# A change to a kernel

A Trainium2 kernel in raw Bass. Each change is traced through the code before it is run; then its result is given, and at the end why.

## The inputs

From the reference program:

~~~python
kernel_name = 'mk_seq_postln_d1_jaxref_r4_6d01df'
~~~

The reference program's inputs, by name, type and shape:

~~~text
L0_attn_x: float32 [16, 512, 256]
L0_attn_Wq: float32 [256, 256]
L0_attn_bq: float32 [256]
L0_attn_Wk: float32 [256, 256]
L0_attn_bk: float32 [256]
L0_attn_Wv: float32 [256, 256]
L0_attn_bv: float32 [256]
L0_attn_Wo: float32 [256, 256]
L0_attn_bo: float32 [256]
L0_ffn_wqkv: float32 [2, 256, 1536]
L0_ffn_q_scale: float32 [2, 64]
L0_ffn_k_scale: float32 [2, 64]
L0_ffn_wo: float32 [2, 512, 256]
L0_ffn_ln_g: float32 [2, 256]
L0_ffn_ln_b: float32 [2, 256]
L0_ffn_w1: float32 [2, 256, 1364]
L0_ffn_b1: float32 [2, 1364]
L0_ffn_w2: float32 [2, 682, 256]
L0_ffn_b2: float32 [2, 256]
~~~

## The kernel

This version passes the check below. Parts that the changes do not touch are left out, as marked.

~~~python
from contextlib import ExitStack
import numpy as np
import concourse.bass as bass
from concourse import mybir
F32 = mybir.dt.float32
F32R = mybir.dt.float32r
BF16 = mybir.dt.bfloat16
ACT = mybir.ActivationFunctionType
ALU = mybir.AluOpType
AX = mybir.AxisListType
P = 128
SEQS, SEQ, CH = 16, 512, 256
TILES = SEQ // P
CT = CH // P
# ... lines 15 to 19 left out
def need(engine, sem, value):
    if not (isinstance(value, int) and value <= 0):
        engine.wait_ge(sem, value)
def lagged(n, u, lag, steps):
    return (n, 0, u - lag) if u >= lag else (n - 1, 1, u - lag + steps)
def exists(n):
    return not isinstance(n, int) or 0 <= n < SEQS
def less_at_of(ready_at, u):
    return [(i, 1) for i in range(4) if u == ready_at[i] + 2] + [(i, 0) for i in range(4) if u == ready_at[i] + 1]
def head_attention(nc, ctx, x_in, w, x_out, consts, W0=None, raw=None):
    ident, identr, half = consts["ident"], consts["identr"], consts["minus_half"]
    minus_identb = consts["minus_identb"]
    def sb(name, shape, dtype=F32):
        return ctx.enter_context(nc.sbuf_tensor("a_" + name, shape, dtype))
    def sem(name):
        return ctx.enter_context(nc.semaphore("a_" + name))
    def bank(name, shape=(P, 512)):
# ... lines 37 to 53 left out
    oT = [sb(f"oT{i}", [P, CT, P]) for i in range(2)]
    resid = [sb(f"r{i}", [P, CH]) for i in range(2)]
    stats, carrier, mv = sb("stats", [P, 6]), sb("carrier", [P, 1]), [sb(f"mv{i}", [P, 2]) for i in range(2)]
    vareps, rstd, shift = ([sb(f"{n}{i}", [P, 1]) for i in range(2)] for n in ("ve", "rs", "sh"))
    normed = [sb(f"n{i}", [P, CH]) for i in range(2)]
    S = bank("S", (P, HEADS, P))
# ... lines 60 to 89 left out
    s_oT = sem("oT")
# ... lines 91 to 100 left out
    READY_AT = tuple(at[1] for at in QK_AT)
# ... lines 102 to 118 left out
    def parts_at(u):
        first = [(i, part) for i in range(4) if u == READY_AT[i] + 1 for part in range(2)]
        last = [(i, 2) for i in range(4) if u == READY_AT[i] + 2]
        return first[:1] + last + first[1:]
# ... lines 123 to 130 left out
    def _(sp):
# ... lines 132 to 134 left out
        def load_rows(n, qt):
            need(sp, s_r, TILES * n + qt - 1)
# ... lines 137 to 150 left out
        sp.dma_start(bo_row[:], w["bo"].unsqueeze(0)).then_inc(s_w, 16)
# ... lines 152 to 183 left out
    def _(pool):
        def sum_heads(n, u):
            U = UNITS * n + u
            e = probs[u % NE]
            need(pool, s_zt, 2 * U)
# ... lines 189 to 191 left out
            need(pool, s_z, U - 3)
            nc.gpsimd.tensor_tensor(z4[u % 4][:], z8[:, 0:4], z8[:, 4:8], ALU.add).then_inc(s_zt, 1)
        def normalise(n, u):
            e = probs[u % NE][:, DVE_HEADS:]
            pool.wait_ge(s_zi, UNITS * n + u + 1)
            nc.gpsimd.tensor_tensor(e, e, zinv[u % 2][:].unsqueeze(1).to_broadcast([P, HEADS - DVE_HEADS, P]),
                                    ALU.mult).then_inc(s_pp, 1)
        def rstd_of(n, qt):
            m = TILES * n + qt
            pool.wait_ge(s_st, 3 * m + 3)
            need(pool, s_n, m - 1)
# ... lines 203 to 218 left out
    def _(act):
        def evacuate_xT(n):
            for ct in range(CT):
                act.wait_ge(s_pt, 8 * n + ct + 1)
                nc.scalar.activation(xT[:, ct], B[ct][:], ACT.Copy).then_inc(s_xT, 1)
# ... lines 224 to 235 left out
        def normalise_rows(nn, qt):
            m = TILES * nn + qt
            act.wait_ge(s_sh, m + 1)
            need(act, s_out[qt % 2], 16 * (2 * nn + qt // 2))
            nc.scalar.activation(normed[qt % 2][:], resid[qt % 2][:], ACT.Identity, bias=shift[qt % 2][:, 0:1],
                                 scale=rstd[qt % 2][:, 0:1]).then_inc(s_n, 1)
        def one(n, par, r):
            for u in units_of(n):
                if exists(n):
                    U = UNITS * n + u
                    need(act, s_av, U - NE + 1)
                    for b in range(4):
                        hs = slice(4 * b, 4 * b + 4)
# ... lines 249 to 256 left out
                if uu % TILES == TILES - 1 and exists(nn):
                    qt = uu // TILES
                    act.wait_ge(s_av, UNITS * nn + uu + 1)
                    need(act, s_Y, TILES * nn + qt - 1)
                    nc.scalar.activation(oT[qt % 2][:], O[:, 0:CT], ACT.Copy).then_inc(s_oT, 1)
# ... lines 262 to 268 left out
    def _(dve):
        def evacuate_v(n, par, j):
            need(dve, s_av, UNITS * (n - 1))
# ... lines 272 to 274 left out
            for e in range(2):
                last = nc.vector.tensor_tensor(
                    v_pad[par][:, 2 * j:2 * j + 2, :, 48 * e:48 * e + HDIM], src[:, :, :, e],
                    bias[:, :, e].unsqueeze(1).to_broadcast([P, 2, HEADS // 2, HDIM]), ALU.add)
# ... lines 279 to 290 left out
        def one(n, par, r):
            for u in units_of(n):
                if exists(n):
                    U = UNITS * n + u
                    dve.wait_ge(s_S, U + 1)
                    need(dve, s_sub, 4 * U - 4)
# ... lines 297 to 301 left out
                if exists(nn):
# ... lines 303 to 306 left out
                    need(dve, s_av, U)
                    no, _, uo = lagged(n, u, 4, UNITS)
                    if uo % TILES == TILES - 1 and exists(no):
                        dve.wait_ge(s_oT, TILES * no + uo // TILES + 1)
                    nc.vector.reciprocal(ZI, Z).then_inc(s_zr, 1)
                if residual_now:
# ... lines 313 to 315 left out
                    need(dve, s_n, TILES * nr + qt - 1)
                    nc.vector.tensor_tensor(resid[qt % 2][:], Y, x_res[qt % 2][:], ALU.add).then_inc(s_r, 1)
                if exists(nn):
                    dve.wait_ge(s_zr, U + 1)
                    need(dve, s_pp, U - 1)
                    nc.vector.tensor_copy(zinv[uu % 2][:], ZI).then_inc(s_zi, 1)
                    e = probs[uu % NE][:, :DVE_HEADS]
                    nc.vector.tensor_tensor(e, e, ZI.unsqueeze(1).to_broadcast([P, DVE_HEADS, P]),
                                            ALU.mult).then_inc(s_p, 1)
                nn, back, uu = lagged(n, u, 8, UNITS)
                if uu % TILES == TILES - 1 and exists(nn):
# ... lines 327 to 329 left out
                    need(dve, s_n, m - 1)
                    nc.vector.tensor_scalar(shift[qt % 2][:], mv[qt % 2][:, 0:1], rstd[qt % 2][:, 0:1], -1.0,
                                            ALU.mult, ALU.mult).then_inc(s_sh, 1)
# ... lines 333 to 350 left out
    def _(pe):
        def piece_free(n, piece):
            if piece < 2:
                need(pe, s_vv, 2 * n - 1 + piece)
# ... lines 355 to 358 left out
        def transpose_x(n):
            for ct in range(CT):
                piece_free(n, ct)
                for t in range(TILES):
                    last = nc.tensor.transpose(B[ct][:, t * P:(t + 1) * P], x_tok[:, t, ct * P:(ct + 1) * P], ident[:])
                last.then_inc(s_pt, 1)
        def project_qk(n, i, k):
# ... lines 366 to 370 left out
            last = nc.tensor.matmul(B[ot][:], (wq, wk)[which][:, k, ot * P:(ot + 1) * P], xT[:, k],
                                    start=(k == 0), stop=(k == CT - 1), skip_group_check=True)
            if k == CT - 1:
                last.then_inc(s_pt, 1)
        def less_part(n, i, part):
            which, ot = divmod(i, CT)
            pe.wait_ge(s_part, part_count(n, i, part))
            nc.tensor.matmul(B[ot][:], minus_identb[:], parts[which][:, part, ot], start=False, stop=True,
                             skip_group_check=True).then_inc(s_less, 1)
        def project_v(n, tile, k):
# ... lines 381 to 383 left out
            last = nc.tensor.matmul(B[j][:, t * CH:(t + 1) * CH], xT[:, k, tile * P:(tile + 1) * P], wv[:, k],
                                    start=(k == 0), stop=(k == CT - 1), skip_group_check=True)
            if t == 1 and k == CT - 1:
                last.then_inc(s_pt, 1)
        def output(n, uu):
            qt = uu // TILES
            m = TILES * n + qt
            pe.wait_ge(s_oT, m + 1)
            nc.tensor.matmul(Y, ones_b[:], bo_rows[:], start=True, stop=False, skip_group_check=True)
            for k in range(CT):
                last = nc.tensor.matmul(Y, oT[qt % 2][:, k], wo[:, k], start=False, stop=(k == CT - 1),
                                        skip_group_check=True)
            last.then_inc(s_Y, 1)
        def scores_bank(n, par, r, u, b):
# ... lines 398 to 403 left out
            need(pe, s_exp, 4 * U - 3 + b)
# ... lines 405 to 410 left out
        def less_max(U, u):
            pe.wait_ge(s_nm, U + 1)
            for b in range(4):
                nc.tensor.matmul(S[:, 4 * b:4 * b + 4], identr[:],
                                 negmax[u % 2][:].unsqueeze(1).to_broadcast([P, 4, P]),
                                 start=False, stop=True, skip_group_check=True).then_inc(s_sub, 1)
        def times_v(nn, uu, pn, part):
            qt, kt = uu // TILES, uu % TILES
            t, e = divmod(part, 2)
            if part == 0:
                if kt == 0:
                    need(pe, s_oT, TILES * nn + qt)
# ... lines 423 to 427 left out
            for g in range(4):
                last = nc.tensor.matmul(
                    O[32 * g:32 * g + 32, t], v_pad[pn][:, kt, 4 * t + g, 32 * e:32 * e + 32],
                    probs[uu % NE][:, JH * t + 2 * g + e], start=(kt == 0 and t == 0 and e == 0),
                    stop=(kt == TILES - 1 and e == 1 and t == 1), tile_position=(0, 32 * g),
                    skip_group_check=True)
            if part == 3:
                last.then_inc(s_av, 1)
        def sum_z(nn, uu):
            U = UNITS * nn + uu
            need(pe, s_zr, U)
            pe.wait_ge(s_zt, 2 * U + 2)
            for j in range(4):
                last = nc.tensor.matmul(Z, ident[:], z4[uu % 4][:, j], start=(j == 0), stop=(j == 3),
                                        skip_group_check=True)
# ... lines 443 to 500 left out
def make_constants(nc, ctx):
    def sb(name, shape, dtype=F32):
        return ctx.enter_context(nc.sbuf_tensor("c_" + name, shape, dtype))
    c = {"ident": sb("ident", [P, P]), "identr": sb("identr", [P, P], F32R),
# ... lines 505 to 507 left out
    with nc.Block() as block:
        @block.gpsimd
        def _(pool):
            nc.gpsimd.memset(c["minus_half"][:], -0.5).then_inc(s_i, 1)
            nc.gpsimd.memset(c["ident"][:], 0.0).then_inc(s_i, 1)
            pool.wait_ge(s_i, 2)
            nc.gpsimd.affine_select(out=c["ident"][:], in_=c["ident"][:], compare_op=ALU.not_equal, fill=1.0, base=0,
                                    pattern=[[-1, P]], channel_multiplier=1).then_inc(s_i, 1)
        @block.vector
        def _(dve):
            dve.wait_ge(s_i, 3)
            nc.vector.tensor_copy(c["identr"][:], c["ident"][:]).then_inc(s_i, 1)
            nc.vector.tensor_copy(c["identb"][:], c["ident"][:]).then_inc(s_i, 1)
            nc.vector.tensor_scalar(c["minus_identb"][:], c["ident"][:], -1.0, None, ALU.mult).then_inc(s_i, 1)
# ... lines 522 to 524 left out
LHEADS, LDIM = 8, 64
INNER = LHEADS * LDIM
HID = int(CH * 4 * 2 / 3)
CHUNKS = -(-HID // P)
HC = -(-HID // CHUNKS)
LAST = HID - (CHUNKS - 1) * HC
ALL_SEQS = LAYERS * SEQS
ALL_TILES = ALL_SEQS * TILES
MASKED = -1e30
PAIRS = INNER // P
IH = INNER // P
def layer_of(n):
    return n // SEQS
def load_layer(nc, ctx, tag):
    def sb(name, shape, dtype=F32):
        return ctx.enter_context(nc.sbuf_tensor(f"w{tag}_" + name, shape, dtype))
    return {"o": sb("o", [P, IH, CH]), "w2": sb("w2", [P, CHUNKS, CH]),
# ... lines 542 to 545 left out
    name, layer = SPLITS[j]
# ... lines 547 to 559 left out
def layers(nc, ctx, x_a, x_b, y_out, w, W, raw, consts):
    ident, half, identb = consts["ident"], consts["minus_half"], consts["identb"]
    def sb(name, shape, dtype=F32):
        return ctx.enter_context(nc.sbuf_tensor("b_" + name, shape, dtype))
    def sem(name):
        return ctx.enter_context(nc.semaphore("b_" + name))
    def bank(name, shape=(P, 512)):
        return ctx.enter_context(nc.psum_tensor("b_" + name, list(shape), F32))
    x_tok = [sb(f"x{i}", [P, TILES, CH]) for i in range(2)]
    x2 = [sb(f"x2{i}", [P, TILES, CH]) for i in range(2)]
    base_tab = sb("base_tab", [P, TILES, 4, LDIM])
    tab = [sb("tab0", [P, TILES, 4, LDIM]), base_tab]
# ... lines 572 to 577 stand in the diff
    w1 = sb("w1", [P, 2, CT, 2 * HID], F32R)
# ... lines 579 to 584 stand in the diff
    ssc = sb("ssc", [P, 2 * LHEADS])
    ln_ss, guess = sb("ln_ss", [P, 2 * LHEADS]), sb("guess", [P, 2 * LHEADS])
    newton, three_halves = sb("newton", [P, 2 * LHEADS]), sb("three_halves", [P, 2 * LHEADS])
    rn = [sb(f"rn{i}", [P, 2 * LHEADS]) for i in range(2)]
    qT = sb("qT", [P, 2, PAIRS, P], F32R)
    kT = sb("kT", [P, 2, PAIRS, 2, P], F32R)
    v = sb("v", [P, TILES, INNER])
    mx = sb("mx", [P, 4])
    nb = [sb(f"nb{i}", [P, 4]) for i in range(2)]
    probs = [sb(f"p{i}", [P, 4, 2 * P]) for i in range(2)]
# ... lines 595 to 601 stand in the diff
    mv, ve, rstd, shift = ([sb(f"{n}{i}", [P, 2]) for i in range(2)] for n in ("mv", "ve", "rstd", "shift"))
    hn = sb("hn", [P, CH])
    hnT = sb("hnT", [P, 2, CT, SEQ], F32R)
    hnT32 = sb("hnT32", [P, CT, P])
    a_sb = [sb(f"a{i}", [P, CHUNKS, 2 * P]) for i in range(2)]
    g_sb = [sb(f"g{i}", [P, CHUNKS, 2 * P]) for i in range(2)]
    xo = [sb(f"xo{i}", [P, 2, CH]) for i in range(2)]
    x0 = [sb(f"x0{i}", [P, 2, CH]) for i in range(2)]
    fstats = sb("fstats", [P, 2, 6])
    fmv, fve, frstd = (sb(n, [P, 2, 2]) for n in ("fmv", "fve", "frstd"))
    y = x0
    X = [bank(f"X{i}") for i in range(3)]
    SB = bank("S", (P, 4, 2 * P))
    M = bank("M")
    F = [bank(f"F{i}", (P, 2, 2 * P)) for i in range(2)]
    s_w = sem("weights")
    s_c = sem("constants")
    s_tab = sem("tables")
    s_x = [sem(f"x_loaded{i}") for i in range(2)]
# ... lines 621 to 626 stand in the diff
    s_high, s_split = sem("weights_high"), sem("weights_split")
    s_q, s_k, s_v = sem("q"), sem("k"), sem("v")
    s_sq = sem("squares")
    s_ve = sem("v_evacuated")
    s_rot = sem("rot_products")
    s_ss = sem("sums_of_squares")
    s_qr = sem("q_rotated")
    s_ks = sem("k_sum")
    s_ls = sem("ln_squares")
    s_gs = sem("norms_guessed")
    s_nw = sem("newton_step")
    s_rn = sem("norms")
    s_kr = sem("k_rotated")
    s_qkT = sem("qkT")
    s_qkTe = sem("qkT_evacuated")
    s_qkTl = sem("qkT_low")
    s_S = sem("scores")
    s_mx = sem("row_max")
    s_nb = sem("exp_bias")
    s_pr = sem("probs")
    s_PT = sem("probs_transposed")
# ... lines 648 to 656 stand in the diff
    s_st = sem("ln_stats")
    s_rs = sem("ln_rstd")
    s_lsh = sem("ln_shift")
    s_hn = sem("ln_normed")
    s_F = sem("F")
    s_Fg = sem("F_gate")
    s_Fa = sem("F_value")
    s_ge = sem("gelu")
    s_um = [sem("gated_first"), sem("gated_second")]
    s_w2 = sem("w2")
    s_xo = sem("xo")
    s_fs = sem("final_stats")
# ... lines 669 to 673 left out
    def split_weights(j):
        dst, cols = (wqkv, 3 * INNER) if SPLITS[j][0] == "wqkv" else (w1, 2 * HID)
        return raw[:, :, 0:cols], dst[:, HIGH], dst[:, LOW]
    def split_at(n, w_):
        return {(0, 2): 1, (SEQS - 1, 2): 2, (SEQS, 3): 3}.get((n, w_)) if isinstance(n, int) else None
# ... lines 679 to 683 left out
    def gated(engine, unit, n, w_, t):
# ... lines 685 to 687 left out
        cols = slice(t * P, (t + 1) * P)
        engine.wait_ge(s_ge, 2 * m + h + 1)
        engine.wait_ge(s_Fa, 3 * (TILES * m + 2 * h + 2))
        unit.tensor_tensor(a_sb[h][0:HC, 0:CHUNKS - 1, cols], a_sb[h][0:HC, 0:CHUNKS - 1, cols],
                           g_sb[h][0:HC, 0:CHUNKS - 1, cols], ALU.mult)
        unit.tensor_tensor(a_sb[h][0:LAST, CHUNKS - 1, cols], a_sb[h][0:LAST, CHUNKS - 1, cols],
                           g_sb[h][0:LAST, CHUNKS - 1, cols], ALU.mult).then_inc(s_um[t], 1)
    def tile_exists(t):
        return not isinstance(t, int) or 0 <= t < ALL_TILES
    def seq_exists(n):
        return not isinstance(n, int) or 0 <= n < ALL_SEQS
    def sequences(engine, one):
# ... lines 700 to 703 left out
        for layer, first, end in ((0, 4, SEQS - 2), (1, SEQS + 2, 2 * SEQS - 2)):
            with engine.Fori(0, (end - first) // 2) as i:
                for j in range(2):
                    one(2 * i + (first + j), j, i + first // 2, lambda d: layer)
# ... lines 708 to 712 left out
    def _(sp):
# ... lines 714 to 720 left out
        H = LDIM // 2
        for layer in range(LAYERS):
# ... lines 723 to 728 left out
        def one(n, par, r, layer):
            for w_ in range(TILES):
                T = TILES * n + w_
                j = {(0, 0): 1, (0, 3): 2, (SEQS - 1, 3): 3}.get((n, w_)) if isinstance(n, int) else None
# ... lines 733 to 736 left out
                if tile_exists(T - 1):
# ... lines 738 to 755 left out
                if w_ == (2 if isinstance(n, int) and n == SEQS + 1 else 1) and seq_exists(n + 1) and seq_exists(n):
                    need(sp, s_x2, TILES * n)
                    if isinstance(n, int) and SEQS <= n + 1 <= SEQS + 2:
# ... lines 759 to 764 left out
                        sp.wait_ge(s_stored[h], 16 * m)
                        sp.dma_start(x0[h][:], x_a[bass.ts(m - SEQS, 1), h * 2 * P:(h + 1) * 2 * P, :]
                                     .rearrange("a (t p) c -> p (a t) c", p=P)).then_inc(s_x0[h], 16)
                if isinstance(n, int) and n == ALL_SEQS + 1 and w_ == 2:
                    break
        sequences(sp, one)
        for h in range(2):
            sp.wait_ge(s_stored[h], 16 * ALL_SEQS)
    @block.gpsimd
    def _(pool):
        def rotate(t):
            pool.wait_ge(s_rot, 2 * t + 1)
# ... lines 777 to 782 stand in the diff
            pool.wait_ge(s_nw, 3 * t + 1)
            nc.gpsimd.tensor_tensor(newton[:], newton[:], ssc[:], ALU.mult).then_inc(s_nw, 1)
            pool.wait_ge(s_nw, 3 * t + 2)
            nc.gpsimd.tensor_tensor(newton[:], newton[:], three_halves[:], ALU.add).then_inc(s_nw, 1)
            pool.wait_ge(s_nw, 3 * t + 3)
            need(pool, s_pr, 2 * t - 2)
# ... lines 789 to 800 stand in the diff
            nc.gpsimd.affine_select(out=mask[i][:, 1 - i], in_=mask[i][:, 1 - i], compare_op=ALU.is_ge, fill=MASKED,
                                    base=0, pattern=[[1, P]], channel_multiplier=-1).then_inc(s_c, 1)
        rotate(0)
        norms(0, 0)
# ... lines 805 to 814 stand in the diff
                    rotate(T + 1)
                if tile_exists(T + 1):
                    norms(T + 1, (w_ + 1) % 2)
                if w_ % 2 == 0:
                    h, d, m = finished_half(n, w_)
                    if seq_exists(m) and layer(-d) == LAYERS - 1:
                        j = 2 * (m - SEQS) + h
                        pool.wait_ge(s_fs, 6 * j + 6)
                        nc.gpsimd.tensor_tensor(frstd[:, :, 0], fve[:, :, 0], half[:, 0:2], ALU.pow).then_inc(s_fr, 1)
                if tile_exists(T - 1):
                    p = (w_ + 1) % 2
                    pool.wait_ge(s_st, 4 * (T - 1) + 4)
                    need(pool, s_hn, T - 2)
                    nc.gpsimd.tensor_tensor(rstd[p][:, 0:1], ve[p][:, 0:1], half[:, 0:1], ALU.pow).then_inc(s_rs, 1)
                if w_ % 2 == 0:
                    gated(pool, nc.gpsimd, n, w_, 1)
                if isinstance(n, int) and n == ALL_SEQS + 1 and w_ == 2:
                    break
# ... lines 833 to 846 stand in the diff
                need(act, s_hnl, T - 2)
                for ct in range(CT):
# ... lines 849 to 855 stand in the diff
            for dst, src in ((hn[:, 0:P], x2[par2][:, w2_, 0:P]), (hn[:, P:CH], hs[:, w2_])):
                last = nc.scalar.activation(dst, src, ACT.Identity, bias=shift[p][:, 0:1], scale=rstd[p][:, 0:1])
            last.then_inc(s_hn, 1)
        def squares(t):
            act.wait_ge(s_q, t + 1)
            need(act, s_ss, 2 * t - 1)
            nc.scalar.activation(sq[:, 0], X[0][:], ACT.Square).then_inc(s_sq, 1)
            act.wait_ge(s_k, t + 1)
            nc.scalar.activation(sq[:, 1], X[1][:], ACT.Square).then_inc(s_sq, 1)
        def guess_norms(t):
            act.wait_ge(s_ss, 2 * t + 2)
            nc.scalar.activation(ln_ss[:], ssc[:], ACT.Ln, scale=-2.0).then_inc(s_ls, 1)
            act.wait_ge(s_ls, t + 1)
            need(act, s_rn, t)
            nc.scalar.activation(guess[:], ln_ss[:], ACT.Exp, scale=-0.5).then_inc(s_gs, 1)
        def evacuate_v(t, w_):
            act.wait_ge(s_v, t + 1)
            need(act, s_AV, t - 2)
            nc.scalar.activation(v[:, w_], X[2][:], ACT.Copy).then_inc(s_ve, 1)
        def gate(T, i, w_, layer):
            c = 3 * (w_ % 2) + i
            rows = HC if c < CHUNKS - 1 else LAST
            act.wait_ge(s_F, 3 * (T - TILES) + i + 1)
            nc.scalar.activation(g_sb[w_ // 2][0:rows, c], F[i % 2][0:rows, 1], ACT.Identity,
                                 bias=W[layer(-1)]["b1"][0:rows, 1, c:c + 1]).then_inc(s_Fg, 1)
        def split_high(j):
            need(act, s_raw, 16 * j)
            if j == 2:
                act.wait_ge(s_v, TILES * SEQS)
            if j == 3:
                act.wait_ge(s_F, 3 * TILES * SEQS)
            src, high, _ = split_weights(j)
# ... lines 888 to 895 stand in the diff
        evacuate_v(0, 0)
        def one(n, par, r, layer):
            for w_ in range(TILES):
                T = TILES * n + w_
                p = w_ % 2
                live, feed = tile_exists(T), seq_exists(n - 1)
                if tile_exists(T - 2):
                    layernorm(T - 2, p, (w_ - 2) % TILES, par if w_ >= 2 else 1 - par)
                if live:
                    act.wait_ge(s_qkT, 2 * T + 1)
                    nc.scalar.activation(qT[:, HIGH], X[0][:].rearrange("p (b q) -> p b q", q=P), ACT.Copy).then_inc(s_qkTe, 1)
                    act.wait_ge(s_qkT, 2 * T + 2)
                    nc.scalar.activation(kT[:, HIGH, :, p], X[1][:].rearrange("p (b q) -> p b q", q=P), ACT.Copy
                                         ).then_inc(s_qkTe, 1)
# ... lines 910 to 919 stand in the diff
                    squares(T + 1)
                if live:
                    act.wait_ge(s_PT, 2 * T + 1)
                    evacuate_PT(w_, 0)
                if w_ % 2 == 0:
                    h, d = (1, 2) if w_ == 0 else (0, 1)
                    m = n - d
                    if seq_exists(m):
                        act.wait_ge(s_Fg, 3 * (TILES * m + 2 * h + 2))
# ... lines 929 to 937 stand in the diff
                    exps(T, w_, 1)
                if tile_exists(T + 1):
                    evacuate_v(T + 1, (w_ + 1) % TILES)
                if feed:
                    gate(T, 2, w_, layer)
                if live:
                    act.wait_ge(s_PT, 2 * T + 2)
                    evacuate_PT(w_, 1)
                if split_at(n, w_) is not None:
                    split_high(split_at(n, w_))
                if isinstance(n, int) and n == ALL_SEQS + 1 and w_ == 2:
                    break
        def keys(w_):
            return slice(0, P) if w_ == 0 else slice(0, 2 * P)
        def exps(T, w_, hf):
            act.wait_ge(s_nb, 2 * T + hf + 1)
            for e in range(2):
                for ps in range(2):
                    i, h = 2 * e + ps, 4 * hf + 2 * ps + e
                    last = nc.scalar.activation(probs[hf][:, i, keys(w_)], SB[:, i, keys(w_)], ACT.Exp,
                                                bias=nb[hf][:, i:i + 1], scale=rn[w_ % 2][:, h:h + 1],
                                                accum_out=rs[w_ % 2][:, h:h + 1])
            last.then_inc(s_pr, 1)
        def evacuate_PT(w_, hf):
            nc.scalar.activation(PT[hf][:, :, keys(w_)], SB[:, :, keys(w_)], ACT.Copy).then_inc(s_PTe, 1)
        sequences(act, one)
    @block.vector
    def _(dve):
        def rot_products(t, w_, layer):
            for i in range(2):
                dve.wait_ge(s_sq, 2 * t + i + 1)
                need(dve, s_qkT, 2 * t - 1 + i)
                src = X[i][:].rearrange("p (h d) -> p h d", d=LDIM)
                rows = tab[layer][:, w_]
                cos = rows[:, 2 * i].unsqueeze(1).to_broadcast([P, LHEADS, LDIM])
                sin = rows[:, 2 * i + 1].unsqueeze(1).to_broadcast([P, LHEADS, LDIM])
                H = LDIM // 2
                nc.vector.tensor_tensor(t1[i][:], src, cos, ALU.mult)
                nc.vector.tensor_tensor(t2[i][:, :, 0:H], src[:, :, H:LDIM], sin[:, :, 0:H], ALU.mult)
                nc.vector.tensor_tensor(t2[i][:, :, H:LDIM], src[:, :, 0:H], sin[:, :, H:LDIM], ALU.mult
                                        ).then_inc(s_rot, 1)
            nc.vector.tensor_reduce(out=ss[:].rearrange("p (a h) -> p a h", a=2), in_=sq[:], axis=AX.X, op=ALU.add
                                    ).then_inc(s_ss, 1)
            dve.wait_ge(s_ss, 2 * t + 1)
            need(dve, s_rn, t)
            nc.vector.tensor_scalar(ssc[:], ss[:], 1e-24, -0.5, ALU.max, ALU.mult).then_inc(s_ss, 1)
        def scale_k(t, p):
            dve.wait_ge(s_rn, t + 1)
            nc.vector.tensor_tensor(t1[1][:], t1[1][:], rn[p][:, LHEADS:2 * LHEADS].unsqueeze(2)
                                    .to_broadcast([P, LHEADS, LDIM]), ALU.mult).then_inc(s_kr, 1)
        def low_qkT(T, i, p):
            dst, high = ((qT[:, LOW], qT[:, HIGH]), (kT[:, LOW, :, p], kT[:, HIGH, :, p]))[i]
# ... lines 990 to 992 left out
        def row_max(T, w_, hf):
            cols = slice(0, P) if w_ == 0 else slice(0, 2 * P)
            dve.wait_ge(s_S, 2 * T + hf + 1)
            nc.vector.tensor_reduce(out=mx[:], in_=SB[:, :, cols], axis=AX.X, op=ALU.max).then_inc(s_mx, 1)
            dve.wait_ge(s_mx, 2 * T + hf + 1)
            nc.vector.scalar_tensor_tensor(
                out=nb[hf][:].rearrange("p (e s) -> p e s", e=2), in0=mx[:].rearrange("p (e s) -> p e s", e=2),
                scalar=-1.0, in1=rn[w_ % 2][:, 4 * hf:4 * hf + 4].rearrange("p (s e) -> p e s", e=2),
                op0=ALU.mult, op1=ALU.mult).then_inc(s_nb, 1)
        def value(T, i, w_, layer):
            c = 3 * (w_ % 2) + i
            rows = HC if c < CHUNKS - 1 else LAST
            dve.wait_ge(s_Fg, 3 * (T - TILES) + i + 1)
            nc.vector.tensor_scalar(a_sb[w_ // 2][0:rows, c], F[i % 2][0:rows, 0],
                                    W[layer(-1)]["b1"][0:rows, 0, c:c + 1], None, ALU.add).then_inc(s_Fa, 1)
        def split_low(j):
            dve.wait_ge(s_high, j + 1)
            src, high, low = split_weights(j)
            nc.vector.tensor_tensor(low, src, high, ALU.subtract).then_inc(s_split, 1)
        def low_hT(T, w_):
            p = (w_ + 1) % 2
            dve.wait_ge(s_hTe, T + 2)
            nc.vector.tensor_tensor(hT0[p][:, LOW], X[2][:, 0:P], hT0[p][:, HIGH], ALU.subtract)
            nc.vector.tensor_tensor(hT1[p][:, LOW, 1:P + 1], X[2][:, P:2 * P], hT1[p][:, HIGH, 1:P + 1], ALU.subtract)
# ... lines 1017 to 1023 stand in the diff
        for layer in range(LAYERS):
            need(dve, s_tab, TILES * layer)
            for t in range(TILES):
                nc.vector.tensor_tensor(tab[layer][:, t], base_tab[:, t], srow[layer][:], ALU.mult).then_inc(s_tab, 1)
        dve.wait_ge(s_tab, LAYERS * TILES)
        rot_products(0, 0, 0)
        scale_k(0, 0)
        def one(n, par, r, layer):
            for w_ in range(TILES):
                T = TILES * n + w_
                p = w_ % 2
                live, feed = tile_exists(T), seq_exists(n - 1)
                if tile_exists(T - 2):
                    dve.wait_ge(s_rs, T - 1)
# ... lines 1038 to 1059 stand in the diff
                    n1, w1_ = back(n, w_, 1)
                    p1 = par if w_ >= 1 else 1 - par
                    dve.wait_ge(s_wo, T)
                    nc.vector.tensor_tensor(x2[p1][:, w1_], M[:, 0:CH], x_tok[p1][:, w1_], ALU.add).then_inc(s_x2, 1)
                if finished(n, w_, layer):
                    final_stats(*finished(n, w_, layer))
                if tile_exists(T + 1):
                    rot_products(T + 1, (w_ + 1) % TILES, layer(0 if w_ < 3 else 1))
                if feed:
                    value(T, 1, w_, layer)
                if live:
                    row_max(T, w_, 1)
# ... lines 1072 to 1075 left out
                if tile_exists(T + 1):
# ... lines 1077 to 1079 left out
                if tile_exists(T - 1):
# ... lines 1081 to 1093 left out
                if seq_exists(m):
                    t, pm = w_ % 2, par if d == 2 else 1 - par
                    dve.wait_ge(s_w2, 4 * m + 2 * h + t + 1)
                    if t == 0 and not (isinstance(m, int) and m == 0):
# ... lines 1098 to 1101 left out
                if isinstance(n, int) and n == ALL_SEQS + 1 and w_ == 2:
# ... lines 1103 to 1120 left out
        def final_norm(m, h):
            j = 2 * (m - SEQS) + h
            dve.wait_ge(s_fr, j + 1)
            for t in range(2):
                last = nc.vector.tensor_scalar(y[h][:, t], xo[h][:, t], fmv[:, t, 0:1], frstd[:, t, 0:1],
                                               ALU.subtract, ALU.mult)
            last.then_inc(s_y, 1)
        sequences(dve, one)
    @block.tensor
    def _(pe):
        PART_PAIRS = [(HIGH, HIGH), (HIGH, LOW), (LOW, HIGH)]
        def keys(w_):
# ... lines 1133 to 1140 stand in the diff
                if wn == 0:
                    pe.wait_ge(s_x[pn], x_count(n + 1, pn))
                for ct in range(CT):
                    last = nc.tensor.transpose(X[2][:, ct * P:(ct + 1) * P], x_tok[pn][:, wn, ct * P:(ct + 1) * P], ident[:])
            if tile_exists(T - 2):
                pe.wait_ge(s_hn, T - 1)
                for ct in range(CT):
                    last = nc.tensor.transpose(X[2][:, (2 + ct) * P:(3 + ct) * P], hn[:, ct * P:(ct + 1) * P], ident[:])
            last.then_inc(s_hT, 1)
        counts = {}
        def x_count(n, pn):
            return 16 * (n // 2 + 1) if isinstance(n, int) else counts["next"]
        def projection_ready(t, layer):
            pe.wait_ge(s_hTl, t + 1)
            if isinstance(t, int) and t % (TILES * SEQS) == 0:
                pe.wait_ge(s_split, SPLITS.index(("wqkv", layer)) + 1)
            need(pe, s_qkTl, 2 * t)
        def project(i, signal):
            for k in range(CT):
                for a, b in PART_PAIRS:
                    last = nc.tensor.matmul(X[i][:], hT_of(k, a), wqkv[:, b, k, i * INNER:(i + 1) * INNER],
# ... lines 1162 to 1165 left out
        def hT_of(k, part):
            p = tile_parity["next"]
            return hT0[p][:, part] if k == 0 else hT1[p][:, part, 0:P]
        def scores(T, w_, hf):
            need(pe, s_PTe, 2 * T + hf)
            cols = keys(w_)
            m = mask[w_ % 2][:].rearrange("p a q -> p (a q)")[:, cols]
            for e in range(2):
                nc.tensor.matmul(SB[:, 2 * e:2 * e + 2, cols], identb[:],
                                 m.unsqueeze(1).to_broadcast([P, 2, cols.stop]), start=True, stop=False,
                                 skip_group_check=True)
            if hf == 0:
                pe.wait_ge(s_qkTl, 2 * T + 2)
            for ps in range(2):
                for e in range(2):
                    rows = slice(64 * e, 64 * e + 64)
                    for a, b in PART_PAIRS:
                        last = nc.tensor.matmul(SB[:, 2 * e + ps, cols], qT[rows, a, 2 * hf + ps],
                                                kT[rows, b, 2 * hf + ps].rearrange("p a q -> p (a q)")[:, cols],
                                                start=False, stop=True, skip_group_check=True)
            last.then_inc(s_S, 1)
        def transpose_probs(T, w_, hf):
            pe.wait_ge(s_pr, 2 * T + hf + 1)
            for i in range(4):
                for a in range(1 if w_ == 0 else 2):
                    last = nc.tensor.transpose(SB[:, i, a * P:(a + 1) * P], probs[hf][:, i, a * P:(a + 1) * P], ident[:])
            last.then_inc(s_PT, 1)
# ... lines 1193 to 1206 stand in the diff
            f = 3 * (T - TILES) + i
            c, hf = 3 * (w_ % 2) + i, w_ // 2
            if i == 0:
                if w_ % 2 == 0:
                    pe.wait_ge(s_hnl, T - 2)
                if isinstance(T, int) and T % (TILES * SEQS) == TILES:
                    pe.wait_ge(s_split, SPLITS.index(("w1", layer(-1))) + 1)
                need(pe, s_Fa, f)
            elif i == 1:
                need(pe, s_Fa, f - 2)
                need(pe, s_xo, T - 6)
            else:
                pe.wait_ge(s_Fa, f - 1)
            size = HC if c < CHUNKS - 1 else LAST
            for part in range(2):
                for k in range(CT):
                    col = part * HID + c * HC
                    for a, b in PART_PAIRS:
                        last = nc.tensor.matmul(F[i % 2][0:size, part], w1[:, a, k, col:col + size],
                                                hnT[:, b, k, hf * 2 * P:(hf + 1) * 2 * P],
                                                start=(k == 0 and (a, b) == PART_PAIRS[0]),
# ... lines 1228 to 1234 stand in the diff
        project(0, s_q)
        project(1, s_k)
        project(2, s_v)
        def one(n, par, r, layer):
            for w_ in range(TILES):
                T = TILES * n + w_
                live, feed = tile_exists(T), seq_exists(n - 1)
                counts["next"] = 16 * (r + 1 + par)
                tile_parity["next"] = (w_ + 1) % 2
                if live:
                    pe.wait_ge(s_qr, T + 1)
                    for b in range(PAIRS):
                        last = nc.tensor.transpose(X[0][:, b * P:(b + 1) * P], t1[0][:, 2 * b:2 * b + 2].rearrange("p h d -> p (h d)"), ident[:])
                    last.then_inc(s_qkT, 1)
                    pe.wait_ge(s_kr, T + 1)
                    for b in range(PAIRS):
                        last = nc.tensor.transpose(X[1][:, b * P:(b + 1) * P], t1[1][:, 2 * b:2 * b + 2].rearrange("p h d -> p (h d)"), ident[:])
                    last.then_inc(s_qkT, 1)
                if feed:
                    hidden(T, 0, w_, layer)
                if tile_exists(T + 1) or tile_exists(T - 2):
                    transpose_h(T, n, w_, par)
                if tile_exists(T - 1):
                    n1, w1_ = back(n, w_, 1)
                    times_v(T - 1, w1_, 1)
# ... lines 1260 to 1274 stand in the diff
                    last.then_inc(s_wo, 1)
                if tile_exists(T + 1):
                    project(1, s_k)
                if live:
                    transpose_probs(T, w_, 0)
                if feed:
                    hidden(T, 1, w_, layer)
                if live:
                    scores(T, w_, 1)
                    need(pe, s_x2, T)
                    pe.wait_ge(s_ve, T + 1)
                    times_v(T, w_, 0)
                if tile_exists(T + 1):
# ... lines 1288 to 1291 left out
                if seq_exists(m):
# ... lines 1293 to 1298 left out
                    for c in range(CHUNKS):
                        rows = HC if c < CHUNKS - 1 else LAST + 1
                        last = nc.tensor.matmul(F[1][:, t], a_sb[h][0:rows, c, t * P:(t + 1) * P],
                                                W[layer(-d)]["w2"][0:rows, c], start=(c == 0), stop=(c == CHUNKS - 1))
# ... lines 1303 to 1305 left out
                if isinstance(n, int) and n == ALL_SEQS + 1 and w_ == 2:
                    break
        sequences(pe, one)
def rotary_tables():
    d = np.arange(0, LDIM, 2, dtype=np.float32)
    t = np.arange(SEQ, dtype=np.float32)
    freqs = t[:, None] * (np.float32(1.0) / np.float32(10000.0) ** (d / np.float32(LDIM)))[None, :]
    base = (d + np.float32(0.4 * LDIM)) / np.float32(1.4 * LDIM)
    scale = base[None, :] ** ((t - np.float32(SEQ // 2)) / np.float32(64.0))[:, None]
    cos, sin = np.cos(freqs), np.sin(freqs)
    both = lambda a, b: np.concatenate([a, b], axis=1)
# ... lines 1317 to 1319 left out
def build(nc, w, y_out):
    x_a = nc.dram_tensor("x_after_heads", (SEQS, SEQ, CH), F32).ap()
    x_b = nc.dram_tensor("x_after_layer", (SEQS, SEQ, CH), F32).ap()
    with ExitStack() as ctx:
        consts = make_constants(nc, ctx)
        W0 = load_layer(nc, ctx, 0)
        raw = ctx.enter_context(nc.sbuf_tensor("raw_weights", [P, CT, 3 * INNER], F32))
# ... lines 1327 to 1331 left out
def kernel(**inputs):
# ... lines 1333 to 1340 left out
    def swapped(a):
        return np.concatenate([a[..., LDIM // 2:], a[..., :LDIM // 2]], axis=-1)
# ... lines 1343 to 1362 left out
~~~

## The check

Each version is built for the chip and then run in the instruction-level simulator with its race detector on. The run must end, and the outputs must be finite and agree with the reference within bounds. A version can fail by a data race, a semaphore race, a deadlock, NaN or inf, wrong values, a read of memory that it has not written, or a refusal by the build. The simulator fills memory that was never written with NaN and refuses most reads of bytes that still belong to an earlier tile.

## Change 1, to the kernel above

~~~diff
--- before.py
+++ after.py
@@ -572,6 +572,7 @@
     srow = [sb(f"srow{i}", [P, 4, LDIM]) for i in range(LAYERS)]
     mask = [sb(f"mask{i}", [P, 2, P], BF16) for i in range(2)]
     zero_col = sb("zero_col", [P, 1])
+    one_col = sb("one_col", [P, 1])
     carrier = sb("carrier", [P, 1])
     HIGH, LOW = 0, 1
     wqkv = sb("wqkv", [P, 2, CT, 3 * INNER], F32R)
@@ -579,6 +580,7 @@
     hT0 = [sb(f"hT0{i}", [P, 2, P], F32R) for i in range(2)]
     hT1 = [sb(f"hT1{i}", [P, 2, P + 2], F32R) for i in range(2)]
     sq = sb("sq", [P, 2, LHEADS, LDIM])
+    rwide = sq[:, 1].rearrange("p h d -> p (h d)")
     t1 = [sb(f"t1{i}", [P, LHEADS, LDIM]) for i in range(2)]
     t2 = [sb(f"t2{i}", [P, LHEADS, LDIM]) for i in range(2)]
     ss = sb("ss", [P, 2 * LHEADS])
@@ -595,7 +597,7 @@
     rs = [sb(f"rs{i}", [P, LHEADS]) for i in range(2)]
     rinv = sb("rinv", [P, LHEADS])
     PT = [sb(f"PT{i}", [P, 4, 2 * P]) for i in range(2)]
-    o_n = sb("o_n", [P, INNER])
+    oU = sb("oU", [P, IH, P])
     oT = sb("oT", [P, IH, P])
     hs = sb("hs", [P, TILES, P])
     stats = sb("stats", [P, 2, 6])
@@ -621,6 +623,7 @@
     s_x0 = [sem(f"x0_loaded{i}") for i in range(2)]
     s_hT = sem("hT")
     s_hTe = sem("hT_evacuated")
+    s_hne = sem("hnT_evacuated")
     s_hTl = sem("hT_low")
     s_hnl = sem("hnT_low")
     s_raw = sem("raw_weights")
@@ -648,9 +651,10 @@
     s_PTe = sem("PT_evacuated")
     s_AV = sem("av")
     s_ri = sem("row_sums_inverted")
-    s_on = sem("o_normalised")
-    s_oT = sem("oT")
-    s_oTe = sem("oT_evacuated")
+    s_rw = sem("inverses_widened")
+    s_oU = sem("oU_evacuated")
+    s_R = sem("inverse_sums_spread")
+    s_oTn = sem("oT_normalised")
     s_wo = sem("o_projected")
     s_x2 = sem("x2")
     s_sh = [sem(f"shifted{i}") for i in range(TILES)]
@@ -777,6 +781,11 @@
             nc.gpsimd.tensor_tensor(t1[0][:], t1[0][:], t2[0][:], ALU.add).then_inc(s_qr, 1)
             pool.wait_ge(s_rot, 2 * t + 2)
             nc.gpsimd.tensor_tensor(t1[1][:], t1[1][:], t2[1][:], ALU.add).then_inc(s_ks, 1)
+        def spread_inverses(t):
+            pool.wait_ge(s_ri, t + 1)
+            need(pool, s_R, t)
+            nc.gpsimd.tensor_tensor(sq[:, 1], rinv[:].unsqueeze(2).to_broadcast([P, LHEADS, LDIM]),
+                                    one_col[:].unsqueeze(2).to_broadcast([P, LHEADS, LDIM]), ALU.mult).then_inc(s_rw, 1)
         def norms(t, p):
             pool.wait_ge(s_gs, t + 1)
             nc.gpsimd.tensor_tensor(newton[:], guess[:], guess[:], ALU.mult).then_inc(s_nw, 1)
@@ -789,12 +798,13 @@
             nc.gpsimd.tensor_tensor(rn[p][:], newton[:], guess[:], ALU.mult).then_inc(s_rn, 1)
         nc.gpsimd.memset(zero_col[:], 0.0).then_inc(s_c, 1)
         nc.gpsimd.memset(three_halves[:], 1.5).then_inc(s_c, 1)
+        nc.gpsimd.memset(one_col[:], 1.0).then_inc(s_c, 1)
         for i in range(2):
             nc.gpsimd.memset(hT1[i][:].bitcast(F32), 0.0).then_inc(s_c, 1)
             nc.gpsimd.memset(a_sb[i][:], 1.0).then_inc(s_c, 1)
             nc.gpsimd.memset(mask[i][:], 0.0).then_inc(s_c, 1)
         nc.gpsimd.memset(hs[:], 0.0).then_inc(s_c, 1)
-        pool.wait_ge(s_c, 9)
+        pool.wait_ge(s_c, 10)
         for i in range(2):
             nc.gpsimd.affine_select(out=mask[i][:, i], in_=mask[i][:, i], compare_op=ALU.is_ge, fill=MASKED, base=0,
                                     pattern=[[-1, P]], channel_multiplier=1).then_inc(s_c, 1)
@@ -805,10 +815,12 @@
         def one(n, par, r, layer):
             for w_ in range(TILES):
                 T = TILES * n + w_
+                if tile_exists(T - 1):
+                    spread_inverses(T - 1)
                 if tile_exists(T - 2):
                     slot = (w_ - 2) % TILES
                     cols = slice(slot * P, (slot + 1) * P)
-                    pool.wait_ge(s_hTe, T + 2)
+                    pool.wait_ge(s_hne, T - 1)
                     nc.gpsimd.tensor_tensor(hnT[:, LOW, :, cols], hnT32[:], hnT[:, HIGH, :, cols], ALU.subtract
                                             ).then_inc(s_hnl, 1)
                 if tile_exists(T + 1):
@@ -833,14 +845,18 @@
         sequences(pool, one)
     @block.scalar
     def _(act):
-        def evacuate_hT(T, n, w_, layer):
+        def evacuate_hT(T, w_):
             act.wait_ge(s_hT, T + 2)
             if tile_exists(T + 1):
                 p = (w_ + 1) % 2
                 nc.scalar.activation(hT0[p][:, HIGH], X[2][:, 0:P], ACT.Copy)
                 nc.scalar.activation(hT1[p][:, HIGH, 1:P + 1], X[2][:, P:2 * P], ACT.Copy)
                 last_col = zero_col[:] if (w_ + 1) % TILES == TILES - 1 else X[2][:, 2 * P - 1:2 * P]
-                last = nc.scalar.activation(hT1[1 - p][:, HIGH, 0:1], last_col, ACT.Copy)
+                nc.scalar.activation(hT1[1 - p][:, HIGH, 0:1], last_col, ACT.Copy).then_inc(s_hTe, 1)
+        def evacuate_hnT(T, n, w_, layer):
+            act.wait_ge(s_hT, T + 2)
+            if tile_exists(T + 1):
+                act.wait_ge(s_hTl, T + 2)
             if tile_exists(T - 2):
                 n2, w2_ = back(n, w_, 2)
                 W2 = W[layer(0 if w_ >= 2 else -1)]
@@ -849,7 +865,7 @@
                     for dst in (hnT[:, HIGH, ct, w2_ * P:(w2_ + 1) * P], hnT32[:, ct]):
                         last = nc.scalar.activation(dst, X[2][:, (2 + ct) * P:(3 + ct) * P], ACT.Identity,
                                                     bias=W2["ln_b"][:, ct:ct + 1], scale=W2["ln_g"][:, ct:ct + 1])
-            last.then_inc(s_hTe, 1)
+                last.then_inc(s_hne, 1)
         def layernorm(t, p, w2_, par2):
             act.wait_ge(s_lsh, t + 1)
             need(act, s_hT, t + 3)
@@ -888,8 +904,8 @@
             nc.scalar.activation(high, src, ACT.Copy).then_inc(s_high, 1)
         split_high(0)
         act.wait_ge(s_w, WEIGHTS)
-        act.wait_ge(s_c, 13)
-        evacuate_hT(-1, -1, 3, lambda d: 0)
+        act.wait_ge(s_c, 14)
+        evacuate_hT(-1, 3)
         squares(0)
         nc.scalar.preload_act_table_set("natural_log_exp_and_others")
         guess_norms(0)
@@ -910,10 +926,12 @@
                 if feed:
                     gate(T, 0, w_, layer)
                 if tile_exists(T + 1) or tile_exists(T - 2):
-                    evacuate_hT(T, n, w_, layer)
+                    evacuate_hT(T, w_)
                 if tile_exists(T - 1):
-                    act.wait_ge(s_oT, T)
-                    nc.scalar.activation(oT[:], M[:], ACT.Copy).then_inc(s_oTe, 1)
+                    act.wait_ge(s_AV, T)
+                    nc.scalar.activation(oU[:], M[:].rearrange("p (b q) -> p b q", q=P), ACT.Copy).then_inc(s_oU, 1)
+                if tile_exists(T - 2):
+                    evacuate_hnT(T, n, w_, layer)
                 if live:
                     exps(T, w_, 0)
                 if tile_exists(T + 1):
@@ -929,9 +947,10 @@
                         nc.scalar.activation(g_sb[h][0:HC, 0:CHUNKS - 1], g_sb[h][0:HC, 0:CHUNKS - 1], ACT.Gelu)
                         nc.scalar.activation(g_sb[h][0:LAST, CHUNKS - 1], g_sb[h][0:LAST, CHUNKS - 1], ACT.Gelu
                                              ).then_inc(s_ge, 1)
-                        nc.scalar.preload_act_table_set("natural_log_exp_and_others")
                 if feed:
                     gate(T, 1, w_, layer)
+                if w_ % 2 == 0:
+                    nc.scalar.preload_act_table_set("natural_log_exp_and_others")
                 if tile_exists(T + 1):
                     guess_norms(T + 1)
                 if live:
@@ -1017,7 +1036,7 @@
             last_col = zero_col[:] if (w_ + 1) % TILES == TILES - 1 else X[2][:, 2 * P - 1:2 * P]
             nc.vector.tensor_tensor(hT1[1 - p][:, LOW, 0:1], last_col, hT1[1 - p][:, HIGH, 0:1], ALU.subtract
                                     ).then_inc(s_hTl, 1)
-        dve.wait_ge(s_c, 13)
+        dve.wait_ge(s_c, 14)
         split_low(0)
         low_hT(-1, 3)
         dve.wait_ge(s_w, WEIGHTS)
@@ -1038,22 +1057,22 @@
                     need(dve, s_hn, T - 3)
                     nc.vector.tensor_scalar(shift[p][:, 0:1], mv[p][:, 0:1], rstd[p][:, 0:1], -1.0,
                                             ALU.mult, ALU.mult).then_inc(s_lsh, 1)
+                if tile_exists(T - 1):
+                    dve.wait_ge(s_pr, 2 * T)
+                    need(dve, s_rw, T - 1)
+                    nc.vector.reciprocal(rinv[:], rs[1 - p][:]).then_inc(s_ri, 1)
                 if live:
                     low_qkT(T, 0, p)
                 if live:
                     low_qkT(T, 1, p)
                 if feed:
                     value(T, 0, w_, layer)
-                if tile_exists(T - 1):
-                    dve.wait_ge(s_AV, T)
-                    nc.vector.reciprocal(rinv[:], rs[1 - p][:]).then_inc(s_ri, 1)
-                    dve.wait_ge(s_ri, T)
-                    nc.vector.tensor_tensor(o_n[:].rearrange("p (h d) -> p h d", d=LDIM),
-                                            M[:].rearrange("p (h d) -> p h d", d=LDIM),
-                                            rinv[:].unsqueeze(2).to_broadcast([P, LHEADS, LDIM]), ALU.mult
-                                            ).then_inc(s_on, 1)
                 if tile_exists(T + 1):
                     low_hT(T, w_)
+                if tile_exists(T - 1):
+                    dve.wait_ge(s_R, T)
+                    nc.vector.tensor_tensor(oT[:], M[:].rearrange("p (b q) -> p b q", q=P), oU[:], ALU.mult
+                                            ).then_inc(s_oTn, 1)
                 if live:
                     row_max(T, w_, 0)
                 if tile_exists(T - 1):
@@ -1133,8 +1152,9 @@
             return slice(0, P) if w_ == 0 else slice(0, 2 * P)
         def transpose_h(T, n, w_, par):
             need(pe, s_ve, min(T + 1, ALL_TILES) if isinstance(T, int) else T + 1)
-            if not (isinstance(T, int) and T < 0):
-                pe.wait_ge(s_hTe, T + 1)
+            if tile_exists(T - 1):
+                need(pe, s_hTe, T + 1 if not isinstance(T, int) else min(T + 1, ALL_TILES))
+            need(pe, s_hne, T - 2)
             if tile_exists(T + 1):
                 wn = (w_ + 1) % TILES
                 pn = par if w_ < TILES - 1 else 1 - par
@@ -1193,14 +1213,16 @@
         def times_v(t, w_, hf):
             pe.wait_ge(s_PTe, 2 * t + hf + 1)
             slots = 1 if w_ == 0 else 2
-            for e in range(2):
-                for ps in range(2):
-                    i, h = 2 * e + ps, 4 * hf + 2 * ps + e
-                    for a in range(slots):
-                        first = hf == 0 and i == 0 and a == 0
-                        last = nc.tensor.matmul(M[:, h * LDIM:(h + 1) * LDIM], PT[hf][:, i, a * P:(a + 1) * P],
-                                                v[:, w_ if a == w_ % 2 else w_ - 1, h * LDIM:(h + 1) * LDIM], start=first,
-                                                stop=(hf == 1 and i == 3 and a == slots - 1), skip_group_check=True)
+            for ps in range(2):
+                b = 2 * hf + ps
+                for a in range(slots):
+                    for e in range(2):
+                        rows, h = slice(64 * e, 64 * e + 64), 2 * b + e
+                        last = nc.tensor.matmul(M[rows, b * P:(b + 1) * P],
+                                                v[:, w_ if a == w_ % 2 else w_ - 1, h * LDIM:(h + 1) * LDIM],
+                                                PT[hf][:, 2 * e + ps, a * P:(a + 1) * P],
+                                                start=(b == 0 and a == 0), stop=(b == IH - 1 and a == slots - 1),
+                                                tile_position=(0, 64 * e), skip_group_check=True)
             if hf == 1:
                 last.then_inc(s_AV, 1)
         def hidden(T, i, w_, layer):
@@ -1228,7 +1250,7 @@
                                                 stop=(k == CT - 1 and (a, b) == PART_PAIRS[-1]))
             last.then_inc(s_F, 1)
         pe.wait_ge(s_w, WEIGHTS)
-        pe.wait_ge(s_c, 13)
+        pe.wait_ge(s_c, 14)
         tile_parity["next"] = 0
         transpose_h(-1, -1, 3, 1)
         projection_ready(0, 0)
@@ -1260,15 +1282,16 @@
                 if live:
                     scores(T, w_, 0)
                 if tile_exists(T - 1):
-                    pe.wait_ge(s_on, T)
+                    pe.wait_ge(s_rw, T)
+                    pe.wait_ge(s_oU, T)
                     for b in range(IH):
-                        last = nc.tensor.transpose(M[:, b * P:(b + 1) * P], o_n[:, b * P:(b + 1) * P], ident[:])
-                    last.then_inc(s_oT, 1)
+                        last = nc.tensor.transpose(M[:, b * P:(b + 1) * P], rwide[:, b * P:(b + 1) * P], ident[:])
+                    last.then_inc(s_R, 1)
                 if tile_exists(T + 1):
                     projection_ready(T + 1, layer(0 if w_ < 3 else 1))
                     project(0, s_q)
                 if tile_exists(T - 1):
-                    pe.wait_ge(s_oTe, T)
+                    pe.wait_ge(s_oTn, T)
                     wo = W[layer(0 if w_ >= 1 else -1)]["o"]
                     for b in range(IH):
                         last = nc.tensor.matmul(M[:, 0:CH], oT[:, b], wo[:, b], start=(b == 0), stop=(b == IH - 1))
~~~

### Trace

1. Hunks in order.
 - `one_col` [P,1] is added, and `rwide` is a view of `sq[:, 1]`. `o_n` becomes `oU` [P,IH,P], of equal size.
 - Semaphores: `s_hne`, `s_rw`, `s_oU`, `s_R`, `s_oTn` come in; `s_on`, `s_oT`, `s_oTe` go.
 - Pool: `spread_inverses` writes `sq[:, 1]`. One more memset moves `s_c` from 9 to 10 and from 13 to 14. The hnT LOW step waits on `s_hne`.
 - ACT: the evacuation of X[2] is split in two, M is copied to `oU`, and the table preload moves.
 - DVE: the reciprocal moves early, and `oT = M * oU` is added.
 - PE: the waits of `transpose_h` change, `times_v` swaps its operands, and `rwide` is transposed into M before the output projection.

2. Constants. The memsets are zero_col, three_halves, one_col, 2×3 and hs: 3+6+1 = 10. Four affine_selects bring `s_c` to 14. The pool, ACT, DVE and PE lines shown carry the new numbers. Growth is one [P,1] tile, so no space sum is needed.

3. Does the new `times_v` compute the right layout? The stationary operand is `v[:, slot, h*64:...]`, K=128 by M=64. The moving operand is `PT[hf][:, 2*e+ps, a*P...]`, 128 by 128. The output is M[64e:64e+64, b*P:(b+1)*P], dims by queries. With b = 2hf+ps, h = 2b+e = 4hf+2ps+e, the same head that `exps` places at i = 2e+ps. The column tile (0,64e) agrees with the output's start partition, and 128 fp32 columns stay inside the bank.

4. Accumulation bits. `start` is true at b=0, a=0 for each e. The Trainium skill's PSUM page says such a matmul clears the bits of the bank on the quadrants it writes: e=0 clears quadrants 0-1, e=1 clears 2-3. Neither start touches the other's bits. Later b at a=0 finds clear bits and overwrites; a=1 accumulates. Between hf=0 of tile T-1 (iteration T-1) and hf=1 (iteration T), the printed PE code writes nothing else to M. At w_=0 there is one slot, a=0, and `w_ if a == w_ % 2` selects slot 0. Both matmuls have row tile 0, so no two row tiles share the bank.

5. Layout of the inverses. `rwide[q, h*64+d] = rinv[q,h]`. Transposing block b gives M[64e+d, b*P+q] = rinv[q, 2b+e], matching `oU`. The product is the transposed normalised output, which `oT[:, b]` needs as lhsT. DVE reads one PSUM tensor and one SBUF tensor, which is legal. Pool reads and writes SBUF only. `one_col[:].unsqueeze(2)` is [P,1,1] and broadcasts to [P,8,64]; its writer is ordered by `pool.wait_ge(s_c, 10)`.

6. Does the alias on `sq[:, 1]` race? In iteration T, pool waits `s_ri >= T`. DVE issues that reciprocal after rot_products(T) of iteration T-1, where `dve.wait_ge(s_ss, 2 * t + 1)` has already waited for the reduce that reads `sq`. ACT's write of squares(T) precedes that reduce through `s_sq`. At T=1 the values are `s_ss >= 3`, then `s_ri >= 1`, so pool writes after tile 1's squares are consumed.

7. The other side of the alias: squares(T+1) writes `sq[:, 1]` only after `act.wait_ge(s_k, t + 1)`, which is T+2. PE issues project(1) of T+1 after the `rwide` transposes in iteration T, and matmuls complete in program order. That wait therefore covers the read; squares writes only `sq[:, 0]` before it. The next spread has `need(pool, s_R, t)` as well.

8. `rinv` and `rs`. The reciprocal waits `s_pr >= 2T`, the second half of tile T-1, so all eight accumulated sums precede it. `need(dve, s_rw, T - 1)` protects `rinv`. The same `rs` slot is next written by exps(T+1), which waits on a later DVE `s_nb`.

9. M's chain at T: `s_AV T`, ACT copy, `s_oU T`, PE transposes, `s_R T`, DVE multiply, `s_oTn T`, PE projection, `s_wo T`, x2, then `need(pe, s_x2, T)` before times_v(T,0). Each handover of the bank has a wait. `oU` is next written after `s_AV T+1`, whose times_v follows that x2 and hence the multiply. `oT` is rewritten by DVE after it has waited for `s_wo`.

10. X[2] after the split. `s_hTe` is now raised before the hn half is read. Do ACT and DVE collide on the bank? evacuate_hnT has `act.wait_ge(s_hTl, T + 2)` when tile T+1 exists, so low_hT is finished. Does the next transpose overwrite it? PE has `need(pe, s_hne, T - 2)`, and iteration T-1 leaves `s_hne` at exactly T-2.

11. A sharper question: `projection_ready` waits `s_hTl`, which used to imply the hn evacuation and no longer does, and project(2) overwrites all of X[2]. Its lines in the loop are partly left out. The printed lines ahead of it include times_v(T,0), with `pe.wait_ge(s_PTe, 2 * t + 1)`. ACT raises that count in evacuate_PT(w_,0), queued behind evacuate_hnT, and the ACT queue is strict FIFO. The increment also comes only after exps(T,0) feeds the PE transposes. The lost implication is replaced here for every T that has T+1 and is live.

12. Edges of `s_hTe`. It ends at ALL_TILES, and PE's wait is capped there. At T=0 the wait is dropped because `tile_exists(-1)` is false; projection_ready(0,0) already waited `s_hTl >= 1`, which followed `s_hTe >= 1`. At T=ALL_TILES+1 only the hn half is used and `s_hne` guards it. Pool's `s_hne >= T-1` is met by T=2's first increment and stays in step to the last tile.

13. Cycle check for iteration T. Pool's spread needs DVE's reciprocal, which needs ACT's iteration T-1, and the shift before it needs `s_rs T-1`, from pool's iteration T-1. ACT's oU needs times_v(T-1,1), which needs `s_PTe 2T` from iteration T-1. DVE's low_hT waits for `s_hTe`, which ACT raises ahead of its `s_hTl` wait, so that wait is fed. PE's scores(T,0) need low_qkT, also before `s_R`. hidden(T,0) needs `s_hnl T-2`, from pool's iteration T-1. No edge returns to a later item of the same iteration.

14. hnT. The evacuation at w_=2 writes slot 0 after hidden's reads of the first half at w_=1, ordered by `s_hT`. hnT32 keeps `need(act, s_hnl, T - 2)`.

15. The preload follows gate(T,1), which uses Identity, and precedes guess_norms with Ln. Gelu runs at even w_ only, so Exp and Ln always meet their own set.

16. Weighing. The riskiest new accesses are pool's writes of `sq[:, 1]` and the earlier release of X[2]. The first closes with the `s_ss`/`s_ri` and `s_k` waits, the second with `s_PTe`, `s_hTl` and `s_hne`. What remains is builder acceptance of an fp32 matmul on a 64-column tile, on which the Trainium skill shows no prohibition. The forecast is a pass.

Verdict before the run: it passes the check (chance of passing: 84 in 100).

### Result

The version passed the check.

## Why change 1 passed

A near version failed with a data race:

~~~text
PsumBankConflict: PSUM bank conflict (core 0): Activation READ(b_X2) and the earlier DVE READ(b_X2) both use PSUM bank 2, partitions 0-31, and nothing orders them: the earlier instruction is DVE instruction #1551 and engine Activation is only synchronized with DVE instructions through #1546.
Prior Instruction I-16943 : DVE TensorTensor out=[dt.float32r@b_hT11_set+131:[[260, 128], [1, 128]]] in=[dt.float32@b_X2_set+128:[[512, 128], [1, 128]], dt.float32r@b_hT11_set+1:[[260, 128], [1, 128]]] op=AluOpType.subtract 
[cut]
~~~

From that version to this one:

~~~diff
--- before.py
+++ after.py
@@ -856,4 +856,6 @@
         def evacuate_hnT(T, n, w_, layer):
             act.wait_ge(s_hT, T + 2)
+            if tile_exists(T + 1):
+                act.wait_ge(s_hTl, T + 2)
             if tile_exists(T - 2):
                 n2, w2_ = back(n, w_, 2)
~~~

The easiest place to break was `X[2]`. The old `evacuate_hT` read both halves under one wait and raised `s_hTe` only at the end, so DVE's `low_hT` started after all ACT reads of that bank. The change raises `s_hTe` after the first half and moves the second half into `evacuate_hnT`, while `low_hT` still reads `X[2][:, 0:P]` and `X[2][:, P:2 * P]`. The columns are disjoint, but the bank and quadrants are the same. The PSUM page and the message agree that two engines' accesses to one bank and quadrant must be ordered, reads included.

What orders them is `act.wait_ge(s_hTl, T + 2)` under `if tile_exists(T + 1):`. Without it the near version failed: DVE #1551 reads `b_X2_set+128` and writes `b_hT11_set+131`, the second subtract of `low_hT`, and Activation was synchronized only through #1546. The cut message does not print the ACT instruction; it is likely an activation in `evacuate_hnT`.

The wait cannot deadlock on DVE, since what `low_hT` and the DVE lines ahead of it in iteration T wait for comes from ACT work ahead of `evacuate_hnT` or from earlier iterations. The other new reuse, `sq[:, 1]`, holds through `pool.wait_ge(s_ri, t + 1)` on one side and `act.wait_ge(s_k, t + 1)` on the other.

The trace in hindsight. The forecast was right. Step 10 decided it: it asked whether ACT and DVE collide on the bank and quoted the line whose absence failed the near version. Recounted: `s_c` is 3+6+1 = 10, plus four selects gives 14; after iteration T-1 `s_hne` stands at T-2; the reciprocal's 2T is the second `s_pr` of tile T-1. Step 11 rested partly on left-out lines around project(2), though `s_PTe` is printed and suffices. Step 4's claim that nothing else writes M was limited to printed PE code. The pass settles builder acceptance of the matmul on a 64-column tile, left open in step 16. Behaviour on the chip was not run.

To carry over. When one PSUM evacuation is split and its semaphore is raised after the first part, check that the engine released early is ordered against the remaining reads of the same bank, even when the columns differ and both only read.
